# A change to a kernel

A Trainium2 kernel in raw Bass. Each change is traced through the code before it is run; then its result is given, and at the end why.

## The inputs

The reference program's inputs, by name, type and shape:

~~~text
L0_attn_x: float32 [8, 1024, 256]
L0_attn_w_qkva: float32 [768, 256]
L0_attn_gamma: float32 [256]
L0_ffn_router_w: float32 [256, 8]
L0_ffn_w0_kernel: float32 [8, 256, 1368]
L0_ffn_w1_kernel: float32 [8, 256, 1368]
L0_ffn_wo_kernel: float32 [8, 1368, 256]
~~~

## The kernel

This version passes the check below. Parts that the changes do not touch are left out, as marked.

~~~python
from contextlib import ExitStack
import numpy as np
import concourse.bass as bass
from concourse import mybir
F32 = mybir.dt.float32
F32R = mybir.dt.float32r
BF16 = mybir.dt.bfloat16
I32 = mybir.dt.int32
ALU = mybir.AluOpType
ACT = mybir.ActivationFunctionType
AXX = mybir.AxisListType.X
P = 128
# ... lines 13 to 32 left out
class Chain:
    def __init__(self, eng, sem, per):
        self.eng, self.sem, self.per = eng, sem, per
    def begin(self, turn, done=0):
        self.turn, self.n = turn, done
    def link(self, instruction):
        self.n += 1
        instruction.then_inc(self.sem, 1)
        wait(self.eng, self.sem, self.turn, self.per, self.n)
    def end(self):
        assert self.n == self.per, (self.n, self.per)
def lines(ap):
    return ap.rearrange("p (i q c) -> p q i c", q=4, c=4)
def build(nc, x_in, w_qkva, gamma_in, router_in, w0_in, w1_in, wo_in, out):
    G, S, D = x_in.shape
    E, _, H = w0_in.shape
    CAP = (2 * S // E + 3) // 4 * 4
    KD = D // P
    TILES = S // P
    HT = TILES // 2
    T = HT * P
    NCH = 3 * D // P
    HC = -(-H // P)
    SHORT = 8
# ... lines 57 to 62 stand in the diff
    PW = D // NB
    GT1, GT2, EX1, TOK, SRC = range(5)
    ESLOTS = G * CAP
    NSLOT = E * ESLOTS
    FT = ESLOTS // T
    FJ = T // P
    NTOK = G * S
    UCOL = 2 * KD * P
    WCOL = UCOL + D
    STAGES = 4
    XSLOTS = 3
    XG = TILES * D
    LEAD = 96
    AHEAD = 12
    assert (G, KD, TILES, FT, T, FJ) == (8, 2, 8, 4, 512, 4) and E * 16 <= P
    assert HF == P // 2 and 0 < HR and GATE_REST + HR <= P
    slots = nc.dram_tensor("slots", [NSLOT + 4 * S, REC], F32, kind="Internal").ap()
    x2_rows = [nc.dram_tensor(f"x2_rows{t}", [2 * S + 1, D], F32, kind="Internal").ap() for t in range(FT)]
    out_rows = out.rearrange("g s c -> (g s) c")
    with ExitStack() as ctx:
        def sb(name, shape, dt=F32):
            return ctx.enter_context(nc.sbuf_tensor(name, shape, dt))
        def sem(name):
            return ctx.enter_context(nc.semaphore(name))
        xring = sb("xring", [P, XSLOTS * XG])
        rows2 = sb("rows2", [P, 2, FJ, D])
        rows = sb("rows", [P, 2, TILES, D])
        sb("lead", [P, LEAD])
        xn = sb("xn", [P, HT, D])
        def ahead(name):
            sb(name + "_lead", [P, P - AHEAD - 4])
            tile = sb(name, [P, 2 * KD * T + 8], F32R)[:, 4:4 + 2 * KD * T]
            sb(name + "_tail", [P, AHEAD - 4])
            return tile.rearrange("p (b k t) -> p b k t", b=2, k=KD)
        xThi = ahead("xThi")
        xTlo = ahead("xTlo")
        wThi = sb("wThi", [P, KD, 3 * D], F32R)
        wTlo = sb("wTlo", [P, KD, 3 * D], F32R)
        sig = sb("sig", [P, KD, T])
        y = sb("y", [P, 2, KD, T])
        z = sb("z", [P, 2, KD, T])
        x2nT = sb("x2nT", [P, KD, T])
        whi = sb("whi", [P, HC, UCOL], F32R)
# ... lines 106 to 111 stand in the diff
        before = sb("before", [P, P], BF16)
        ones = sb("ones", [P, P], BF16)
        router = sb("router", [P, KD, E])
        gamma = sb("gamma", [P, KD])
        halves = sb("halves", [P, 2, HT])
        rank = sb("rank", [P, E])
        dump = sb("dump", [P, 2, 2 * TILES])
        tokid = sb("tokid", [P, TILES])
        expert_no = sb("expert_no", [P, 1])
        st1 = sb("st1", [P, 2, HT, 6])
        mv1 = sb("mv1", [P, 2, HT, 2])
        ve1 = sb("ve1", [P, 2, HT])
        sc1 = sb("sc1", [P, 2, 2, HT])
        nb1 = sb("nb1", [P, 2, 2, HT])
        st2 = sb("st2", [P, 2, HT, 6])
        mv2 = sb("mv2", [P, 2, HT, 2])
        ve2 = sb("ve2", [P, 2, HT])
        sc2 = sb("sc2", [P, 2, HT])
        nb2 = sb("nb2", [P, 2, HT])
        mx = sb("mx", [P, TILES])
# ... lines 132 to 145 left out
        part = sb("part", [P, FJ, D])
        gsel = sb("gsel", [P, 2, FJ])
        gslot = sb("gslot", [P, 2, FJ])
        records = sb("records", [P, RING, TILES, REC])
        slot_records = sb("slot_records", [P, FT, FJ, REC])
        fill = sb("fill", [P, 2, FJ, REC])
        zero = sb("zero", [P, D // P])
        wraw = rows[:, 0].rearrange("p j c -> p (j c)")[:, 0:NCH * D].rearrange("p (c d) -> p c d", c=NCH)
        ysb = xring[:, 0:2 * FJ * D].rearrange("p (b j c) -> p b j c", b=2, j=FJ)
        gel = sig
        hf = y[:, 0]
        value_low, value = y[0:HF, 1, 0, :], y[0:HF, 1, 1, :]
        def columns(hc):
            return P if hc != SHORT else HS
        def first_column(hc):
            return hc * P - (P - HS if hc > SHORT else 0)
# ... lines 162 to 164 left out
        pieces = rows[:, 0].rearrange("p j c -> p (j c)").rearrange("p (b j s c) -> p b j s c", b=2, j=FJ, s=NB)
        def moved(n):
            return 16 * NB * NB * ((n - FT) // 2 + 1)
        bank = [ctx.enter_context(nc.psum_tensor(f"bank{i}", [P, 512], F32)) for i in range(8)]
# ... lines 169 to 176 left out
        def in_drain(e, t):
            return e == 0 and t < 2
        KEPT = range(5, HC)
        SPARE = {5: 0, 6: 1, 7: 2}
        assert (HC, KEPT[-1], UCOL) == (11, 10, T)
        def final(e, t):
            return e == E - 1 and t == FT - 1
        def h_high(e, t, hc):
            if final(e, t) and hc in SPARE:
                return whi[:, SPARE[hc], :]
            return hhi[:, hc % 3, :]
        def h_low(e, t, hc):
            if final(e, t) and hc in SPARE:
                return wlo[:, SPARE[hc], :]
            return hlo[:, hc % 3, :]
# ... lines 192 to 194 left out
        def wq_part(w, n):
            return w[:, :, WQ_ORDER[n] * D:(WQ_ORDER[n] + 1) * D]
        def up_gate(e, t, hc):
            return bank[2] if (HC * t + hc) % 2 == 0 or in_drain(e, t) else bank[6]
        def up_value(e, t, hc):
            return bank[0] if e > 0 and (HC * t + hc) % 2 else bank[3]
        def y_half(e, t, j):
            if in_drain(e, t):
                return yb[j // 2][:, (j % 2) * D:(j % 2 + 1) * D]
            return yb[j][:, 0:D]
        def bank_user(e, t, hc):
            c = HC * t + hc
            return c - 1 if in_drain(e, t) or (e, t, hc) == (0, 2, 0) else c - 2
# ... lines 208 to 256 left out
        w_staged = [sem(f"w_staged{i}") for i in range(STAGES)]
        w_hi0 = sem("w_hi0")
        w_split0 = sem("w_split0")
        w_hi = sem("w_hi")
        w_split = sem("w_split")
        rows_loaded = [sem(f"rows_loaded{i}") for i in range(2)]
        rest_made = sem("rest_made")
# ... lines 264 to 277 left out
        h_lo = sem("h_lo")
        down = sem("down")
# ... lines 280 to 285 left out
        def xslot(g, h, j, n=1):
            at = (g.value % XSLOTS) * XG + (h * HT + j) * D
            return xring[:, bass.ds(at, n * D)]
# ... lines 289 to 296 left out
        def live(i, ahead):
            return 0 <= i.value + ahead < G
        def experts(eng, fn):
            for e in range(E):
                fn(e, e == E - 1)
        def weight_loads(sync, e, hc):
            n, at = columns(hc), first_column(hc)
            c = slice(at, at + n)
            s = hc % STAGES
            if hc == SHORT:
                order = "o (k p) h -> p (o k) h" if e == 0 else "o (p k) h -> p (o k) h"
                blocks = short_blocks(stage[:, s, 0:UCOL])
                for w, b, to, a, m in ((w0_in, 0, 0, 0, HF), (w1_in, 0, HF, HF, HR),
                                       (w0_in, 0, GATE_REST, HF, HR), (w1_in, KD, 0, 0, HF)):
                    sync.dma_start(blocks[:, b:b + KD, to:to + m],
                                   w[bass.ds(e, 1), :, at + a:at + a + m].rearrange(order, p=P)).then_inc(
                                       w_staged[s], 16)
            else:
                for k, w in enumerate((w0_in, w1_in)):
                    order = "o (k p) h -> p (o k) h" if e == 0 else "o (p k) h -> p (o k) h"
# ... lines 317 to 329 stand in the diff
        @block.sync
        def _(sync):
            def ring_half(g, h):
                at = (g.value % XSLOTS) * XG + h * HT * D
                return xring[:, bass.ds(at, HT * D)].rearrange("p (j c) -> p j c", j=HT)
            def load_x(g, h):
                if g.value >= XSLOTS:
                    wait(sync, x1_stored[h], g, 16, -16 * (XSLOTS - 1))
                    wait(sync, norm2, g, 2, -2 * XSLOTS + h + 1)
                wait(sync, x_loaded[h], g, 16, 0)
                sync.dma_start(
                    ring_half(g, h),
                    x_in[bass.ds(g.value, 1), h * T:(h + 1) * T, :].rearrange("o (j p) c -> p (o j) c", p=P),
                ).then_inc(x_loaded[h], 16)
            def store_x1(g, h):
                wait(sync, x1_done, g, 2, h + 1)
                wait(sync, x1_stored[h], g, 16, 0)
                sync.dma_start(
                    out[bass.ds(g.value, 1), h * T:(h + 1) * T, :].rearrange("o (j p) c -> p (o j) c", p=P),
                    ring_half(g, h),
                ).then_inc(x1_stored[h], 16)
            def first_weights(a, b):
                for hc in range(a, b):
                    sync.wait_ge(w_split0, chunk_before(hc) + 1)
                    weight_loads(sync, 0, hc)
            def store_x2(g, h):
                wait(sync, norm2, g, 2, h + 1)
                wait(sync, x2_stored[h], g, 16, 0)
                at = g.parity * S + h * T
                sync.dma_start(x2_rows[g.value // 2][at:at + T, :].rearrange("(j p) c -> p j c", p=P),
                               rows[:, g.parity, h * HT:(h + 1) * HT, :]).then_inc(x2_stored[h], 16)
            def empty_slots():
                tile_slots = slots[0:NSLOT, :].rearrange("(e t p j) c -> t p e (j c)", e=E, t=FT, j=FJ)
                for t in range(FT):
                    src = fill[:, t // 2, :, :].rearrange("p j c -> p (j c)")
                    sync.dma_start(tile_slots[t], src.unsqueeze(1).to_broadcast([P, E, FJ * REC])).then_inc(emptied, 16)
                    sync.dma_start(x2_rows[t][2 * S:2 * S + 1, :].rearrange("o (p c) -> p (o c)", p=P),
                                   zero[:, :]).then_inc(emptied, 16)
            def move_pieces(n):
                p = n % 2
                sync.wait_ge(rows_loaded[p], 16 * FJ * (n // 2 + 1))
# ... lines 371 to 385 left out
            for hc in range(STAGES):
# ... lines 387 to 397 left out
            def load_records(e, t):
# ... lines 399 to 404 left out
                src = slots[0:NSLOT, :].rearrange("(e s) c -> e s c", e=E)[bass.ds(e, 1), t * T:(t + 1) * T, :]
# ... lines 406 to 423 left out
            sync.wait_ge(w_split0, HC)
            def expert(e, last):
                for t in range(FT):
# ... lines 427 to 430 left out
                    if t == FT - 1 and not last:
                        for hc in range(HC):
                            sync.wait_ge(w_split, HC * e + HC + chunk_before(hc) + 1)
                            weight_loads(sync, e + 1, hc)
                            if hc == STAGES:
# ... lines 436 to 439 left out
            sync.wait_ge(added, 16 * FJ * FT * E)
        @block.gpsimd
        def _(pool):
# ... lines 443 to 456 left out
            pool.iota(fill[:, :, :, SRC].bitcast(I32), pattern=[[0, 2], [0, FJ]], base=2 * S, channel_multiplier=0)
# ... lines 458 to 460 left out
            pool.iota(fill[:, 0, :, TOK].bitcast(I32), pattern=[[1, FJ]], base=NTOK - T, channel_multiplier=FJ)
            pool.iota(fill[:, 1, :, TOK].bitcast(I32), pattern=[[1, FJ]], base=0,
                      channel_multiplier=FJ).then_inc(fill_made, 1)
# ... lines 464 to 487 left out
            def scatter(a, b):
                for n in range(a, b):
# ... lines 490 to 496 left out
                    for k in range(2):
                        pool.indirect_dma_start(
                            slots[:, :], bass.IndirectOffsetOnAxis(sloti[:, g.ring(RING), k, t:t + 1], 0),
                            records[:, g.ring(RING), t, :], None).then_inc(scattered[t // HT][g.parity], 16)
            def gather(e, t):
# ... lines 502 to 510 left out
                for j in range(FJ):
                    idx = slot_records[:, t, j, SRC:SRC + 1].bitcast(I32)
                    pool.indirect_dma_start(rows2[:, p, j, :], None, x2_rows[t][:, :],
                                            bass.IndirectOffsetOnAxis(idx, 0)).then_inc(rows_loaded[p], 16)
# ... lines 515 to 544 left out
            pool.wait_ge(rows_loaded[1], 16 * FJ)
# ... lines 546 to 550 left out
            def adds(e, t):
                for j in range(FJ):
                    pool.wait_ge(y_read, FT * FJ * e + FJ * t + j + 1 + FJ)
                    idx = slot_records[:, t, j, TOK:TOK + 1].bitcast(I32)
                    pool.indirect_dma_start(out_rows, bass.IndirectOffsetOnAxis(idx, 0),
                                            ysb[:, t % 2, j, :], None, compute_op=ALU.add).then_inc(added, 16)
                if not final(e, t):
                    pool.wait_ge(added, 16 * FJ * FT * e + 16 * FJ * (t + 1))
# ... lines 559 to 575 left out
        def _(act):
            act.sem_inc(y_read, FJ)
# ... lines 578 to 594 left out
            def split1(g, h):
                if g.value == 0:
                    act.wait_ge(consts_loaded, 32)
                wait(act, t1, g, 2, h + 1)
                for k in range(KD):
                    act.activation(xThi[:, h, k, :], tA[k][:, :], ACT.Copy, scale=gamma[:, k:k + 1]).then_inc(split_hi, 1)
            def normalise2(g, h):
                wait(act, fac2, g, 2, h + 1)
                wait(act, x2_stored[h], g, 16, -16)
                wait(act, t2, g, 2, h - 3)
                for j in range(HT):
                    last = act.activation(rows[:, g.parity, h * HT + j, :], xslot(g, h, j), ACT.Identity,
                                          bias=nb2[:, h, j:j + 1], scale=sc2[:, h, j:j + 1])
                last.then_inc(norm2, 1)
            def read_t2(g, h):
                wait(act, t2, g, 2, h + 1)
                wait(act, logits, g, 2, h)
                for k in range(KD):
                    act.activation(x2nT[:, k, :], tC[k][:, :], ACT.Copy).then_inc(x2nT_done, 1)
            def exponent(g):
                wait(act, shifted, g, 1, 1)
                act.activation(ex[:, :, :], dl[:, :, :], ACT.Exp).then_inc(exps, 1)
# ... lines 617 to 626 stand in the diff
                    act.activation(xThi[:, t % 2, k, :], tr[:, :], ACT.Copy).then_inc(fx_hi, 1)
                else:
                    act.wait_ge(turned, KD * FT * (e - 1) + KD * t + k + 1)
                    act.activation(xThi[:, t % 2, k, :], rowsT[:, k, :], ACT.Copy).then_inc(fx_hi, 1)
            def step(i):
                A, B, C, Dg = live(i, 1), live(i, 0), live(i, -1), live(i, -2)
                first = first_chunks.get(i.value, ())
                if i.value == -1:
                    normalise1(Turn(0), 0)
                    projection_weights(1)
                    split1(Turn(0), 0)
                    projection_weights(2)
                    normalise1(Turn(0), 1)
                    sigmoid(Turn(0), 0, 0)
                    first_weights(0)
                    return
                if B:
                    split1(i, 1)
                if B and i.value > 0:
                    sigmoid(i, 0, 0)
# ... lines 647 to 671 left out
                    normalise1(i.plus(1), 1)
                for hc in first:
                    first_weights(hc)
            pipeline(step)
            act.wait_ge(scan_done, 4 * G)
            def drain(t, hc):
                if (t, hc) == (0, 1):
                    exponent(before_last)
                if (t, hc) == (0, 7):
                    normalise2(last_group, 0)
                if (t, hc) == (0, 8):
                    read_t2(last_group, 0)
                if (t, hc) == (0, 9):
                    normalise2(last_group, 1)
                if (t, hc) == (0, 10):
                    read_t2(last_group, 1)
                if (t, hc) == (1, 1):
                    exponent(last_group)
            def next_weights(e, hc):
# ... lines 691 to 697 stand in the diff
                    for hc in range(HC):
                        n = columns(hc)
                        c = HC * t + hc
                        act.wait_ge(up0, HC * FT * e + c + 1)
                        if hc == SHORT:
                            act.activation(gel[0:HF, hc % 2, :], up_gate(e, t, hc)[0:HF, :], ACT.Gelu_apprx_tanh)
                            act.activation(gel[HF:n, hc % 2, :], up_gate(e, t, hc)[GATE_REST:GATE_REST + HR, :],
                                           ACT.Gelu_apprx_tanh).then_inc(gelu_done, 1)
                            act.wait_ge(up1, HC * FT * e + c + 1)
                            act.activation(value_low, up_value(e, t, hc)[HF:2 * HF, :], ACT.Copy).then_inc(low_copied, 1)
                        else:
                            act.activation(gel[0:n, hc % 2, :], up_gate(e, t, hc)[0:n, :],
                                           ACT.Gelu_apprx_tanh).then_inc(gelu_done, 1)
                        act.wait_ge(mul_done, HC * FT * e + c + 1 + FREE_MUL)
                        user = c - 3 if hc >= 3 else c - hc - HC + max(q for q in range(HC) if q % 3 == hc)
                        if final(e, t) and hc in KEPT:
# ... lines 714 to 719 stand in the diff
                        if e == 0:
                            drain(t, hc)
                        if fetch and hc >= 3:
                            next_weights(e, hc - 3)
                        if e > 0 and t == 0 and hc < 3:
                            next_weights(e - 1, HC - 3 + hc)
                    act.wait_ge(gate_done, FT * e + t + 1)
                    act.wait_ge(y_read, FJ * (FT * e + t + 1))
                    if final(e, t):
                        act.wait_ge(rows_free, FT * e + t + 1)
                    if (e, t) == (0, 0):
                        for h in range(2):
                            act.wait_ge(x1_stored[h], 16 * G)
                    for j in range(FJ):
                        if final(e, t):
                            act.wait_ge(final_rows, j + 1)
                        elif j == FJ - 1:
                            act.wait_ge(down, HC * FT * e + HC * (t + 1) + FREE_DOWN)
                        else:
                            filled = j // 2 * 2 + 2 if in_drain(e, t) else j + 1
                            act.wait_ge(rows_done, (FJ - 1) * (FT * e + t) + min(filled, FJ - 1))
                        if in_drain(e, t) or final(e, t):
                            if j == FJ // 2 and not final(e, t):
                                act.wait_ge(down, HC * FT * e + HC * (t + 1) + FREE_DOWN)
                            act.activation(ysb[:, t % 2, j, :], y_half(e, t, j), ACT.Copy,
                                           scale=gslot[:, t % 2, j:j + 1]).then_inc(y_read, 1)
                        else:
                            act.activation(part[:, j, :], yb[j][:, D:2 * D], ACT.Copy,
# ... lines 748 to 750 left out
        def _(dve):
            dve.sem_inc(w_split, HC)
# ... lines 753 to 756 left out
            MIN_VAR = LN_EPS * NORM_MIN ** 2 / D
# ... lines 758 to 771 left out
            def factors1(g):
                wait(dve, pow1, g, 1, 3)
                dve.scalar_tensor_tensor(out=nb1[:, g.parity], in0=mv1[:, :, :, 0], scalar=-1.0, in1=sc1[:, g.parity],
                                         op0=ALU.mult, op1=ALU.mult).then_inc(fac1, 1)
# ... lines 776 to 778 left out
            def factors_half(g, h):
                dve.wait_ge(pow1, 2 * g.value + h + 1)
                dve.scalar_tensor_tensor(out=nb1[:, g.parity, h, :], in0=mv1[:, h, :, 0], scalar=-1.0,
                                         in1=sc1[:, g.parity, h, :], op0=ALU.mult, op1=ALU.mult).then_inc(fac1, 1)
            def split1(g, h, k):
                wait(dve, split_hi, g, 4, 2 * h + k + 1)
                dve.scalar_tensor_tensor(out=xTlo[:, h, k, :], in0=tA[k][:, :], scalar=gamma[:, k:k + 1],
                                         in1=xThi[:, h, k, :].bitcast(F32), op0=ALU.mult,
                                         op1=ALU.subtract).then_inc(split_lo, 1)
            def scan(g, h, ch):
# ... lines 789 to 791 left out
                dve.tensor_tensor_scan(y[:, h, ch, :], sig[:, ch, :], pkv[:, :],
                                       0.0 if h == 0 else y[:, 0, ch, T - 1:T], ALU.mult, ALU.add).then_inc(scan_done, 1)
            def outputs(g, h, ch):
# ... lines 795 to 798 left out
                dve.tensor_tensor(z[:, h, ch, :], pq[:, :], y[:, h, ch, :], ALU.mult).then_inc(z_done, 1)
            def residual(g, h, m):
                wait(dve, back, g, 2, h + 1)
                at = xslot(g, h, 2 * m, 2)
                ins = dve.tensor_tensor(at, at, tC[m][:, :], ALU.add)
# ... lines 804 to 819 left out
            def factors2(g, h):
                wait(dve, pow2, g, 2, h + 1)
                dve.scalar_tensor_tensor(out=nb2[:, h, :], in0=mv2[:, h, :, 0], scalar=-1.0, in1=sc2[:, h, :],
                                         op0=ALU.mult, op1=ALU.mult).then_inc(fac2, 1)
# ... lines 824 to 833 left out
            def choice(g, n):
# ... lines 835 to 843 left out
                elif n == 1:
                    dve.tensor_tensor(dl[:, :, :], lg3, over_experts(mx[:, :]), ALU.subtract).then_inc(shifted, 1)
# ... lines 846 to 849 left out
                elif n == 4:
                    dve.tensor_tensor(raw[:, :, :], ex[:, :, :], over_experts(rs[:, :]), ALU.mult).then_inc(choose_chain, 1)
# ... lines 852 to 856 left out
                elif n in (7, 13):
                    dve.tensor_tensor(dl[:, :, :], eq[:, :, :], ranks, ALU.mult).then_inc(choose_chain, 1)
# ... lines 859 to 863 left out
                elif n == 10:
                    dve.scalar_tensor_tensor(out=flat(ex[:, :, :]), in0=flat(first_mask), scalar=0.0,
                                             in1=flat(raw[:, :, :]), op0=ALU.is_equal,
                                             op1=ALU.mult).then_inc(choose_chain, 1)
# ... lines 868 to 873 left out
            def placing(g, n):
# ... lines 875 to 879 left out
                elif n == 1:
                    dve.tensor_tensor(pos[:, 0, :, :], cum[:, 0, 0:TILES, :], first_mask, ALU.mult)
# ... lines 882 to 886 left out
                elif n == 3:
                    wait(dve, cum_read, g, 1, 1)
                    dve.tensor_tensor(pos[:, 1, :, :], pos[:, 1, :, :], second_mask, ALU.mult).then_inc(place_chain, 1)
# ... lines 890 to 893 left out
                elif n == 5:
# ... lines 895 to 897 left out
                    dve.scalar_tensor_tensor(out=row_gates, in0=psel[:, :, :], scalar=float(CAP), in1=gate[:, :, :],
                                             op0=ALU.is_lt, op1=ALU.mult).then_inc(place_chain, 1)
                elif n == 6:
                    dve.scalar_tensor_tensor(out=slotf[:, :, :], in0=top[:, :, :], scalar=-float(ESLOTS),
                                             in1=psel[:, :, :], op0=ALU.mult, op1=ALU.add).then_inc(place_chain, 1)
                elif n == 7:
                    wait(dve, place_chain, g, 7, 5)
                    dve.scalar_tensor_tensor(out=slotf[:, :, :].rearrange("p k t -> p (k t)"),
                                             in0=slotf[:, :, :].rearrange("p k t -> p (k t)"),
                                             scalar=float(E * ESLOTS + g.value * CAP), in1=dump[:, g.parity],
                                             op0=ALU.add, op1=ALU.subtract).then_inc(place_chain, 1)
                elif n == 8:
                    wait(dve, place_chain, g, 7, 6)
                    dve.scalar_tensor_tensor(out=slotf[:, :, :], in0=row_gates, scalar=0.0, in1=slotf[:, :, :],
                                             op0=ALU.not_equal, op1=ALU.mult).then_inc(place_chain, 1)
# ... lines 913 to 916 left out
                elif n == 10:
                    dve.tensor_scalar(row[:, :, EX1], top[:, 0, :], -1.0, float(E), ALU.mult, ALU.add)
# ... lines 919 to 921 left out
            def projection_weights(n):
# ... lines 923 to 928 left out
                dve.tensor_tensor(wq_part(wTlo, n), wq_raw(n), wq_part(wThi, n).bitcast(F32),
                                  ALU.subtract).then_inc(wq_lo, 1)
            def gates(e, t):
                dve.wait_ge(records_loaded[t], 16 * (e + 1))
                record = slot_records[:, t]
                dve.scalar_tensor_tensor(out=gsel[:, 0, :], in0=record[:, :, EX1], scalar=expert_no[:, :],
                                         in1=record[:, :, GT1], op0=ALU.is_equal, op1=ALU.mult)
                in_gate.begin(Turn(e), t)
                in_gate.link(dve.scalar_tensor_tensor(out=gsel[:, 1, :], in0=record[:, :, EX1],
                                                      scalar=expert_no[:, :], in1=record[:, :, GT2],
                                                      op0=ALU.not_equal, op1=ALU.mult))
                dve.tensor_tensor(gslot[:, t % 2, :], gsel[:, 0, :], gsel[:, 1, :], ALU.add).then_inc(gate_done, 1)
            def prepare(e, t, k):
                p = t % 2
                dve.wait_ge(fx_hi, KD * FT * e + KD * t + k + 1)
                dve.tensor_tensor(xTlo[:, p, k, :], tr[:, :] if e == 0 else rowsT[:, k, :],
                                  xThi[:, p, k, :].bitcast(F32), ALU.subtract).then_inc(fx_lo, 1)
            def turn_rows(e, t, k):
                n, p = FT * e + t, t % 2
# ... lines 948 to 953 stand in the diff
                                  ALU.subtract)
                if hc == SHORT:
                    high = short_blocks(whi[:, hc, :])[:, KD:2 * KD]
                    raw_value = short_blocks(stage[:, hc % STAGES, 0:UCOL])[:, KD:2 * KD]
                    dve.tensor_tensor(high[:, :, HF:2 * HF], raw_value[:, :, 0:HF], high[:, :, 0:HF].bitcast(F32),
                                      ALU.subtract)
# ... lines 960 to 967 stand in the diff
                variance_half(Turn(0), 0)
                factors_half(Turn(0), 0)
                projection_weights(0)
                statistics1(Turn(0), 1)
                spread1(Turn(0), 1)
                variance_half(Turn(0), 1)
                dve.wait_ge(consts_loaded, 32)
                for k in range(KD):
                    split1(Turn(0), 0, k)
                factors_half(Turn(0), 1)
                projection_weights(1)
                projection_weights(2)
                statistics1(Turn(1), 0)
                spread1(Turn(1), 0)
                variance_half(Turn(1), 0)
            def step(i):
                S, A, B, C, Dg = (live(i, n) for n in (2, 1, 0, -1, -2))
                first, ahead, back1, back2 = i.plus(2), i.plus(1), i.plus(-1), i.plus(-2)
                if C:
# ... lines 987 to 1124 left out
                    place(before_last, 0, 4)
                if (t, hc) == (0, 10):
                    place(before_last, 4, 12)
                if (t, hc) == (1, 0):
                    choose(last_group, 0, 2)
                if (t, hc) == (1, 2):
                    choose(last_group, 2, 9)
                if (t, hc) == (1, 3):
                    choose(last_group, 9, 16)
                if (t, hc) == (1, 5):
                    place(last_group, 0, 4)
                if (t, hc) == (1, 6):
                    place(last_group, 4, 12)
            def rows_out(e, t):
                dve.wait_ge(rows_free, FT * e + t + 1)
                for j in range(FJ):
                    dve.wait_ge(part_done, FJ * (FT * e + t - 2) + j + 1)
                    dve.scalar_tensor_tensor(out=ysb[:, t % 2, j, :], in0=y_half(e, t, j),
                                             scalar=gslot[:, t % 2, j:j + 1], in1=part[:, j, :],
                                             op0=ALU.mult, op1=ALU.add).then_inc(y_read, 1)
# ... lines 1145 to 1152 stand in the diff
                    for hc in range(HC):
                        n = columns(hc)
# ... lines 1155 to 1162 stand in the diff
                            dve.tensor_tensor(value, up_value(e, t, hc)[0:HF, :], value_low,
                                              ALU.add).then_inc(value_made, 1)
                            dve.wait_ge(value_made, FT * e + t + 1)
                            dve.tensor_tensor(hf[0:HF, hc % 2, :], value, gel[0:HF, hc % 2, :],
                                              ALU.mult).then_inc(mul_done, 1)
                        else:
# ... lines 1169 to 1176 stand in the diff
                            turn_rows(*divmod(FT * e + t + 1, FT), TURN.index(hc))
                        if hc == PREPARE[0] and t < FT - 1:
                            gates(e, t + 1)
                        elif hc == PREPARE[0] and not last:
                            in_gate.begin(Turn(e), FT)
                            in_gate.link(dve.tensor_scalar(expert_no[:, :], expert_no[:, :], 1.0, None, ALU.add))
                            gates(e + 1, 0)
                        if hc in PREPARE and (t < FT - 1 or not last):
                            prepare(*(e, t + 1) if t < FT - 1 else (e + 1, 0), PREPARE.index(hc))
                        if fetch and hc >= 3:
                            next_weights(e, hc - 3)
                        if e > 0 and t == 0 and hc < 3:
                            next_weights(e - 1, HC - 3 + hc)
                    if not (in_drain(e, t) or final(e, t)):
                        rows_out(e, t)
            experts(dve, expert)
        @block.tensor
        def _(pe):
            pe.sem_inc(down, FREE_DOWN)
            pe.wait_ge(consts_made, 1)
            PARTS = ((0, 0), (0, 1), (1, 0))
            PROJECTED = ((0, 0), (1, 0), (0, 1))
            def third(g, h, ch, part):
                n = 2 * h + ch
                if (g.value, n) == (0, 0):
                    pe.wait_ge(wq_lo, ("kv", "a", "q").index(part) + 1)
                if (g.value, n, part) == (0, 0, "kv"):
# ... lines 1204 to 1209 left out
                if part == "a":
                    wait(pe, sig_done, g, 4, n)
                    project(pa, 2, h, ch).then_inc(a_done, 1)
                elif part == "kv":
# ... lines 1214 to 1218 left out
            def project(dst, which, h, ch, parts=(0, 3)):
                cols = slice((which * KD + ch) * P, (which * KD + ch + 1) * P)
                for m in range(*parts):
                    wp, xp = PROJECTED[m]
                    for k in range(KD):
                        last = pe.matmul(lines(dst[:, :]), (wThi, wTlo)[wp][:, k, cols],
                                         lines((xThi, xTlo)[xp][:, h, k, :]),
# ... lines 1226 to 1239 left out
            def transpose_back(g, h):
# ... lines 1241 to 1245 left out
                for j in range(HT):
                    for k in range(KD):
                        at = (j % 2) * D + k * P
                        last = pe.transpose(tC[j // 2][:, at:at + P], z[:, h, k, j * P:(j + 1) * P], ident[:, :])
# ... lines 1250 to 1260 left out
            def route(g, h):
# ... lines 1262 to 1265 left out
                for j in range(HT):
                    for k in range(KD):
                        at = (h * HT + j) * E
                        last = pe.matmul(lg[:, at:at + E], x2nT[:, k, j * P:(j + 1) * P], router[:, k, :],
                                         start=k == 0, stop=k == KD - 1)
                last.then_inc(logits, 1)
            def count(g):
                wait(pe, masks, g, 1, 1)
                pe.matmul(cum, before[:, :], mask[:, :, :, :], start=True, stop=False)
                for t in range(TILES):
                    rest = TILES - t
                    last = pe.matmul(cum[:, :, t + 1:TILES + 1, :], ones[:, :],
                                     mask[:, :, t:t + 1, :].to_broadcast([P, 2, rest, E]),
# ... lines 1279 to 1287 left out
            def prepare(e, t, k):
# ... lines 1289 to 1291 left out
                if k == 0:
                    pe.wait_ge(rows_loaded[p], 16 * FJ * (t // 2 + 1))
                else:
                    pe.wait_ge(fx_lo, KD * FT * e + KD * t + k)
                for j in range(FJ):
# ... lines 1297 to 1363 left out
            pe.wait_ge(w_split0, HC)
            def up_chunk(e, t, hc):
                c = HC * t + hc
                if t == 0:
                    pe.wait_ge(w_split, HC * e + hc + 1)
# ... lines 1369 to 1371 left out
                if user in range(SHORT, HC * FT, HC):
                    pe.wait_ge(rest_made, FT * e + user // HC + 1)
# ... lines 1374 to 1379 left out
                n = P if hc != SHORT else GATE_REST + HR
                for m, (wp, xp) in enumerate(PARTS):
                    for k in range(KD):
                        at = k * P
                        last = pe.matmul(lines(up_gate(e, t, hc)[0:n, :]), (whi, wlo)[wp][:, hc, at:at + n],
                                         lines((xThi, xTlo)[xp][:, t % 2, k, :]),
                                         start=m == 0 and k == 0, stop=m == 2 and k == KD - 1)
                last.then_inc(up0, 1)
                if (e, t, hc) == (0, 0, 0):
                    pe.wait_ge(scan_done, 4 * G)
                else:
                    pe.wait_ge(mul_done, HC * FT * e + c + FREE_MUL - (1 if e > 1 or (e, c > 1) == (1, True) else 0))
                if hc == SHORT:
                    for xp, n in ((0, 2 * HF), (1, HF)):
                        for k in range(KD):
                            at = (KD + k) * P
                            last = pe.matmul(lines(up_value(e, t, hc)[0:n, :]), whi[:, hc, at:at + n],
                                             lines((xThi, xTlo)[xp][:, t % 2, k, :]),
                                             start=xp == 0 and k == 0, stop=xp == 1 and k == KD - 1,
                                             skip_group_check=True)
                    last.then_inc(up1, 1)
                    return
                for m, (wp, xp) in enumerate(PARTS):
                    for k in range(KD):
                        at = (KD + k) * P
                        last = pe.matmul(lines(up_value(e, t, hc)[:, :]), (whi, wlo)[wp][:, hc, at:at + P],
# ... lines 1406 to 1412 stand in the diff
                if in_drain(e, t) or final(e, t):
                    pe.matmul(lines(y_half(e, t, j)), high, lines(wo[0:n, hc, 0, :]),
                              start=hc == 0 and (final(e, t) or j % 2 == 0), stop=False, skip_group_check=True)
                    pe.matmul(lines(y_half(e, t, j)), high, lines(wo[0:n, hc, 1, :]),
                              start=False, stop=False, skip_group_check=True)
                else:
                    pe.matmul(lines(yb[j][:, :]), high, lines(wo[0:n, hc, :, :].rearrange("p s c -> p (s c)")),
                              start=hc == 0, stop=end, skip_group_check=True)
                return pe.matmul(lines(y_half(e, t, j)), low, lines(wo[0:n, hc, 0, :]),
                                 start=False, stop=end, skip_group_check=True)
            def down_chunk(e, t, hc):
                pe.wait_ge(h_lo, HC * FT * e + HC * t + hc + 1)
                if hc == 0:
                    pe.wait_ge(y_read, FT * FJ * e + FJ * t + FJ)
                if (e, t, hc) == (0, 0, 0):
# ... lines 1428 to 1433 stand in the diff
                        last.then_inc(rows_done, 1)
                last.then_inc(down, 1)
            def down_rows():
                e, t = E - 1, FT - 1
                done = HC * FT * e + HC * t
                pe.wait_ge(h_lo, done + HC - 1)
                for j, chunks in ((0, KEPT[:-1]), (1, KEPT[:2])):
                    for hc in chunks:
                        down_block(e, t, hc, j)
                pe.wait_ge(h_lo, done + HC)
                for j, chunks in enumerate((KEPT[-1:], KEPT[2:], KEPT, KEPT)):
                    for hc in chunks:
                        last = down_block(e, t, hc, j)
                    last.then_inc(final_rows, 1)
            def expert(e, last):
                for t in range(FT):
                    for hc in range(HC):
                        up_chunk(e, t, hc)
                        if hc in PREPARE and (t < FT - 1 or not last):
                            prepare(*(e, t + 1) if t < FT - 1 else (e + 1, 0), PREPARE.index(hc))
                        if e == 0:
                            drain(t, hc)
                        if hc >= 2 and not (final(e, t) and hc - 2 in KEPT):
                            down_chunk(e, t, hc - 2)
                    if final(e, t):
# ... lines 1459 to 1481 left out
~~~

## The check

Each version is built for the chip and then run in the instruction-level simulator with its race detector on. The run must end, and the outputs must be finite and agree with the reference within bounds. A version can fail by a data race, a semaphore race, a deadlock, NaN or inf, wrong values, a read of memory that it has not written, or a refusal by the build. The simulator fills memory that was never written with NaN and refuses most reads of bytes that still belong to an earlier tile.

## Change 1, to the kernel above

~~~diff
--- before.py
+++ after.py
@@ -57,6 +57,8 @@
     HS = H - (HC - 1) * P
     HF, HR = HS // 32 * 32, HS % 32
     GATE_REST = HF + 32
+    LOW, REST = HF, HF + 32
+    assert REST == (T // P - 1) * 32
     REC = 8
     RING = 4
     NB = P // 32
@@ -106,6 +108,8 @@
         wlo = sb("wlo", [P, HC, UCOL], F32R)
         wo = sb("wo", [P, HC, 2, D], F32R)
         stage = sb("stage", [P, STAGES, WCOL])
+        wo_rest = sb("wo_rest", [P, D], F32R)
+        h_rest = sb("h_rest", [P, P], F32R)
         hhi = sb("hhi", [P, 3, T], F32R)
         hlo = sb("hlo", [P, 3, T], F32R)
         ident = sb("ident", [P, P])
@@ -317,13 +321,15 @@
                     src = w[bass.ds(e, 1), :, c].rearrange(order, p=P)
                     dst = stage[:, s, k * KD * P:(k + 1) * KD * P].rearrange("p (k h) -> p k h", k=KD)[:, :, 0:n]
                     sync.dma_start(dst, src).then_inc(w_staged[s], 16)
-            sync.dma_start(stage[0:n, s, 2 * KD * P:WCOL],
-                           wo_in[bass.ds(e, 1), c, :].rearrange("o h m -> h (o m)")).then_inc(w_staged[s], 16)
+            for to, a, m in ((0, 0, HF), (LOW, 0, 32), (REST, HF, HR)) if hc == SHORT else ((0, 0, n),):
+                sync.dma_start(stage[to:to + m, s, UCOL:WCOL],
+                               wo_in[bass.ds(e, 1), at + a:at + a + m, :].rearrange("o h m -> h (o m)")).then_inc(
+                                   w_staged[s], 16)
         first_chunks = {-1: (0,), 0: (1, 2), 1: (3, 4), 2: (5, 6), 3: (7,), 4: (8,), 5: (9,), 6: (10,)}
         assert HC == 11
         def staged(eng, e, hc):
             s = hc % STAGES
-            loads = [5 if c == SHORT else 3 for c in range(s, HC, STAGES)]
+            loads = [7 if c == SHORT else 3 for c in range(s, HC, STAGES)]
             eng.wait_ge(w_staged[s], 16 * (sum(loads) * e + sum(loads[:hc // STAGES + 1])))
         def chunk_before(hc):
             return hc - STAGES if hc >= STAGES else max(c for c in range(HC) if c % STAGES == hc) - HC
@@ -617,10 +623,18 @@
             def projection_weights(n):
                 act.wait_ge(wq_t, n + 1)
                 act.activation(wq_part(wThi, n), wq_raw(n), ACT.Copy).then_inc(wq_hi, 1)
+            def high_out_weights(hc):
+                raw_out = stage[:, hc % STAGES, UCOL:WCOL]
+                if hc != SHORT:
+                    return act.activation(wo[:, hc, 0, :], raw_out, ACT.Copy)
+                n = REST + HR
+                act.activation(wo[0:n, hc, 0, :], raw_out[0:n, :], ACT.Copy)
+                act.activation(wo[LOW:REST, hc, 1, :], raw_out[32:HF, :], ACT.Copy)
+                return act.activation(wo[REST:n, hc, 1, :], raw_out[REST:n, :], ACT.Copy)
             def first_weights(hc):
                 staged(act, 0, hc)
                 act.activation(whi[:, hc, :], stage[:, hc % STAGES, 0:UCOL], ACT.Copy)
-                act.activation(wo[:, hc, 0, :], stage[:, hc % STAGES, UCOL:WCOL], ACT.Copy).then_inc(w_hi0, 1)
+                high_out_weights(hc).then_inc(w_hi0, 1)
             def prepare(e, t, k):
                 if e == 0:
                     act.wait_ge(ft, KD * t + k + 1)
@@ -691,7 +705,7 @@
                 staged(act, e + 1, hc)
                 act.wait_ge(down, HC * FT * e + HC * (FT - 1) + hc + 1 + FREE_DOWN)
                 act.activation(whi[:, hc, :], stage[:, hc % STAGES, 0:UCOL], ACT.Copy)
-                act.activation(wo[:, hc, 0, :], stage[:, hc % STAGES, UCOL:WCOL], ACT.Copy).then_inc(w_hi, 1)
+                high_out_weights(hc).then_inc(w_hi, 1)
             def expert(e, last):
                 for t in range(FT):
                     fetch = t == FT - 1 and not last
@@ -714,6 +728,12 @@
                             user = c - 6
                         if not (final(e, t) and hc in SPARE):
                             act.wait_ge(down, HC * FT * e + user + 1 + FREE_DOWN)
+                        if hc == SHORT:
+                            for j in range(FJ):
+                                act.activation(h_rest[32 * j:32 * j + HR, :],
+                                               hf[REST:REST + HR, hc % 2, j * P:(j + 1) * P], ACT.Copy)
+                            act.activation(h_low(e, t, hc)[0:HF, :], hf[0:HF, hc % 2, :], ACT.Copy)
+                            n = REST + HR
                         act.activation(h_high(e, t, hc)[0:n, :], hf[0:n, hc % 2, :], ACT.Copy).then_inc(h_hi, 1)
                         if hc in PREPARE and (t < FT - 1 or not last):
                             prepare(*(e, t + 1) if t < FT - 1 else (e + 1, 0), PREPARE.index(hc))
@@ -948,6 +968,14 @@
                 dve.wait_ge(pieces_moved[p], moved(n))
                 blocks = pieces[:, p].rearrange("p j s c -> p (j s c)").rearrange("p (n i k) -> p k n i", i=32, k=KD)
                 dve.transpose(rowsT[:, k, :].rearrange("p (n i) -> p n i", i=32), blocks[:, k]).then_inc(turned, 1)
+            def low_out_weights(hc):
+                raw_out, high = stage[:, hc % STAGES, UCOL:WCOL], wo[:, hc, 0, :].bitcast(F32)
+                if hc != SHORT:
+                    return dve.tensor_tensor(wo[:, hc, 1, :], raw_out, high, ALU.subtract)
+                rest = slice(REST, REST + HR)
+                for j in range(FJ):
+                    dve.tensor_tensor(wo_rest[32 * j:32 * j + HR, :], raw_out[rest, :], high[rest, :], ALU.subtract)
+                return dve.tensor_tensor(wo[0:HF, hc, 1, :], raw_out[0:HF, :], high[0:HF, :], ALU.subtract)
             def low_weights(hc):
                 n = UCOL if hc != SHORT else KD * P
                 dve.tensor_tensor(wlo[:, hc, 0:n], stage[:, hc % STAGES, 0:n], whi[:, hc, 0:n].bitcast(F32),
@@ -960,8 +988,7 @@
             def first_weights(hc):
                 dve.wait_ge(w_hi0, hc + 1)
                 low_weights(hc)
-                dve.tensor_tensor(wo[:, hc, 1, :], stage[:, hc % STAGES, UCOL:WCOL], wo[:, hc, 0, :].bitcast(F32),
-                                   ALU.subtract).then_inc(w_split0, 1)
+                low_out_weights(hc).then_inc(w_split0, 1)
             def first_steps():
                 statistics1(Turn(0), 0)
                 spread1(Turn(0), 0)
@@ -1145,8 +1172,7 @@
             def next_weights(e, hc):
                 dve.wait_ge(w_hi, HC * e + hc + 1)
                 low_weights(hc)
-                dve.tensor_tensor(wo[:, hc, 1, :], stage[:, hc % STAGES, UCOL:WCOL], wo[:, hc, 0, :].bitcast(F32),
-                                  ALU.subtract).then_inc(w_split, 1)
+                low_out_weights(hc).then_inc(w_split, 1)
             def expert(e, last):
                 for t in range(FT):
                     fetch = t == FT - 1 and not last
@@ -1155,8 +1181,8 @@
                         c = HC * t + hc
                         dve.wait_ge(gelu_done, HC * FT * e + c + 1)
                         if hc == SHORT:
-                            dve.tensor_tensor(hf[HF:n, hc % 2, :], up_gate(e, t, hc)[HF:n, :], gel[HF:n, hc % 2, :],
-                                              ALU.mult).then_inc(rest_made, 1)
+                            dve.tensor_tensor(hf[REST:REST + HR, hc % 2, :], up_gate(e, t, hc)[HF:n, :],
+                                              gel[HF:n, hc % 2, :], ALU.mult).then_inc(rest_made, 1)
                         dve.wait_ge(up1, HC * FT * e + c + 1)
                         if hc == SHORT:
                             dve.wait_ge(low_copied, FT * e + t + 1)
@@ -1169,8 +1195,16 @@
                             dve.tensor_tensor(hf[0:n, hc % 2, :], up_value(e, t, hc)[0:n, :], gel[0:n, hc % 2, :],
                                               ALU.mult).then_inc(mul_done, 1)
                         dve.wait_ge(h_hi, HC * FT * e + c + 1)
-                        dve.tensor_tensor(h_low(e, t, hc)[0:n, :], hf[0:n, hc % 2, :], h_high(e, t, hc)[0:n, :].bitcast(F32),
-                                          ALU.subtract).then_inc(h_lo, 1)
+                        high, low = h_high(e, t, hc), h_low(e, t, hc)
+                        if hc == SHORT:
+                            for to, a, m in ((low[LOW:REST], 32, 32), (low[REST:REST + HR], REST, HR),
+                                             (high[LOW:REST], 0, 32)):
+                                split = dve.tensor_tensor(to, hf[a:a + m, hc % 2, :], high[a:a + m].bitcast(F32),
+                                                          ALU.subtract)
+                            split.then_inc(h_lo, 1)
+                        else:
+                            dve.tensor_tensor(low[0:n, :], hf[0:n, hc % 2, :], high[0:n, :].bitcast(F32),
+                                              ALU.subtract).then_inc(h_lo, 1)
                         if e == 0:
                             drain(t, hc)
                         if hc in TURN and FT <= FT * e + t + 1 < E * FT:
@@ -1406,7 +1440,23 @@
                                          lines((xThi, xTlo)[xp][:, t % 2, k, :]),
                                          start=m == 0 and k == 0, stop=m == 2 and k == KD - 1)
                 last.then_inc(up1, 1)
+            def down_rest(e, t, j):
+                if in_drain(e, t) or final(e, t):
+                    rest, high = slice(REST, REST + HR), h_high(e, t, SHORT)[REST:REST + HR, j * P:(j + 1) * P]
+                else:
+                    rest, high = slice(32 * j, 32 * j + HR), h_rest[32 * j:32 * j + HR, :]
+                return pe.matmul(lines(y_half(e, t, j)), high, lines(wo_rest[rest, :]), start=False, stop=False,
+                                 skip_group_check=True)
+            def down_short(e, t, j):
+                n = REST + HR
+                for h, part in ((h_high, 0), (h_low, 1)):
+                    last = pe.matmul(lines(y_half(e, t, j)), h(e, t, SHORT)[0:n, j * P:(j + 1) * P],
+                                     lines(wo[0:n, SHORT, part, :]), start=False, stop=False, skip_group_check=True)
+                return last
             def down_block(e, t, hc, j):
+                if hc == SHORT:
+                    down_short(e, t, j)
+                    return down_rest(e, t, j)
                 n = columns(hc)
                 high, low = (h(e, t, hc)[0:n, j * P:(j + 1) * P] for h in (h_high, h_low))
                 end = hc == HC - 1
@@ -1428,6 +1478,13 @@
                     pe.wait_ge(z_done, 4 * G)
                 if (e, t, hc) == (0, 2, 0):
                     pe.wait_ge(cum_read, G)
+                if hc == SHORT and not (in_drain(e, t) or final(e, t)):
+                    for j in range(FJ):
+                        down_short(e, t, j)
+                    for j in range(FJ):
+                        last = down_rest(e, t, j)
+                    last.then_inc(down, 1)
+                    return
                 for j in range(FJ):
                     last = down_block(e, t, hc, j)
                     if hc == HC - 1 and j < FJ - 1:
~~~

### Trace

1. The hunks in order.
 - Constants LOW, REST and an assert.
 - New SBUF tiles wo_rest [128, 256] and h_rest [128, 128], both F32R.
 - The SHORT `wo` load becomes three DMAs into stage rows; `staged` counts 7 rather than 5.
 - ACT `high_out_weights` fills wo part 0, and two row ranges of part 1 for SHORT; it is used in first_weights and next_weights.
 - ACT for SHORT writes h_rest, h_low[0:HF] and h_high[0:REST+HR].
 - DVE `low_out_weights` fills wo_rest and wo[0:HF, SHORT, 1]; it is used in both weight paths.
 - The DVE rest product goes to hf[REST:REST+HR]; the SHORT split becomes three subtractions.
 - PE gains down_rest and down_short; down_block and down_chunk branch on SHORT.

2. Constants. HF = 64 by `HF == P // 2`, so LOW = 64 and REST = 96. `T // P - 1` is 3, and 3*32 = 96, so the assert holds. `GATE_REST + HR <= P` bounds REST + HR by 128, because GATE_REST is also HF + 32. HR is at most 31, so a 32-row block holds it.

3. Loads. For SHORT the triples are (0, 0, 64), (64, 0, 32), (96, 64, HR). Stage rows 0-63 hold wo rows 0-63, rows 64-95 hold rows 0-31 again, and rows 96 on hold the rest. Every row in 0:96+HR is written, and the new reader takes `raw_out[0:n]` with n = REST + HR, so no unwritten row is read. The increments are 4 up loads + 3 = 7, matching `7 if c == SHORT`. Slot 0 carries chunks 0, 4, 8: 3+3+7 = 13 loads per expert, and chunk 8 of expert 0 waits for 208. The sync queue reloads a slot only after the earlier chunk's w_split0 or w_split, so no later DMA fills the count early. That closes the count.

4. Does the algebra still cover all products? h_high rows: 0-63 high; 64-95 low of rows 0-31; 96+ high rest. wo part 0: 0-63 high; 64-95 high of rows 0-31; 96+ high rest. h_low rows: 0-63 high again (the ACT copy); 64-95 low of rows 32-63; 96+ low rest. wo part 1: 0-63 low; 64-95 from `raw_out[32:HF]`, high of rows 32-63; 96+ high rest. The two matmuls give high*high, low*high and high*low for 64 rows, plus high*high and low*high for the rest. down_rest adds the rest's high*wo_low. All three products appear once.

5. Who writes hf rows 64-95 before ACT copies `hf[0:n]` with n = 96+HR? Chunk 8 uses hf slot 0; its rest product writes 96 on and its main product 0-63. Rows 64-95 still hold chunk 6, written by `hf[0:n, hc % 2, :]` with n = 128 in the same tile. They are finite and ordered by mul_done. ACT's copy of them into h_high[64:96] is replaced by the DVE's third subtraction, `(high[LOW:REST], 0, 32)`, after `dve.wait_ge(h_hi, ...)`. The stale values never reach PE, because down waits h_lo.

6. Is the DVE triple legal and ordered? Inputs of each entry start together: 32 and 32, 96 and 96, 0 and 0. The Trainium skill on the Vector engine warns about two SBUF inputs starting in different quadrants; that is not met here. Only the outputs shift. The third write touches high[64:96], which none of the three inputs reads (32:64, 96:96+HR, 0:32). The rest product reads PSUM rows 64 on and gel rows 64 on, and writes row 96 on. In low_out_weights both inputs start at 96, and outputs at 0, 32, 64, 96. One PSUM input per instruction holds.

7. Can ACT overwrite h_rest or hlo while PE still reads? For chunk 8 `user = c - 3`, or c - 6 in the final tile, and 8 is not in SPARE, so ACT waits for `down` of chunk 5 or 2 of the same tile. PE issues the previous tile's SHORT down earlier, and matmuls complete in program order. With hlo slot 2, chunk 5 was the last user in an ordinary tile, chunk 2 in the final one. Before h_hi all ACT writes are issued, including h_rest; DVE waits h_hi, PE waits h_lo. Both sides close.

8. wo and wo_rest reuse. ACT's next_weights waits `down` for chunk hc of the last tile. For hc = 8 that increment follows the last down_rest, so wo parts 0 and 1 and wo_rest are free. DVE writes wo_rest after w_hi. `w_split` fires on the last DVE instruction, after the wo_rest writes; PE's up_chunk waits for it at t = 0 before chunk 8's down. The chunk 8 fetch falls at (e+1, t = 0, hc = 0), via `HC - 3 + hc`. wo part 1 has two writers, ACT on rows 64 on and DVE on 0-63, which are disjoint rows. Closed.

9. PSUM. Ordinary tiles: j = 0..3 use row tiles 0, 32, 64, 96 in yb[0] to yb[3], each `yb[j][:, 0:D]`, so concurrent row tiles write different banks. The PSUM page warns of two different row tiles in one bank; within one tile (e, t) that would need two j to share a bank, and only in_drain does. There rest is `slice(REST, REST + HR)` for all j, one row tile, with full-row matmuls between successive rest matmuls. Operands lhsT and rhs start at the same partition each time. `start=False, stop=False` is right because SHORT is neither hc 0 nor 10; the last chunk still closes. The D:2D half was begun by chunk 0 and receives other chunks, so `part` still reads written data.

10. Final tile and counts. down_rows calls down_block for 8, which uses h_high rows 96 on; hhi slot 2 is kept since 9 and 10 take slots 0 and 1. In the early return `down` rises once, and rows_done belongs to hc 10 only. No semaphore count besides w_staged changes, and no wait was removed.

11. Space. The new tiles add 1024 + 512 = 1536 bytes per partition. Printed large tiles through router come to about 198 KB; part, records and small tiles bring it near 208 KB against about 208 KiB. The left-out declarations prevent an exact total, so a small build risk stays.

12. Weighing. No fault follows from the printed lines. The riskiest access is the ACT copy of hf[64:96] and its replacement in h_high, closed by chunk 6's full-row write and by the h_hi and h_lo chain; second is the row-tiled down_rest, closed by one bank per j. The residual doubt is space. The forecast is a pass.

Verdict before the run: it passes the check (chance of passing: 79 in 100).

### Result

The version passed the check.

## Why change 1 passed

A near version failed with a data race:

~~~text
PsumBankConflict: PSUM bank conflict (core 0): PE WRITE(bank4) and the earlier PE WRITE(bank4) both use PSUM bank 4, partitions 0-31, and nothing orders them: the earlier instruction is PE instruction #1410 and engine PE is only synchronized with PE instructions through #1367. PSUM collision: two Tensor Engine matmuls from different row tiles (stationary operands at SBUF partitions 0 and 32, tiling mode 32x128) write the same PSUM bank quadrant (partitions 0-127 and 0-127) without ordering. The PE array runs different row tiles of one tiling mode concurrently; on trn2 this is NRT error 1004 (PSUM_COLLISION) at 4 or more fp32 columns per matmul and silently wrong sums at 1-2 columns.
[cut]
~~~

From that version to this one:

~~~diff
--- before.py
+++ after.py
@@ -59,4 +59,5 @@
     GATE_REST = HF + 32
     LOW, REST = HF, HF + 32
+    assert REST == (T // P - 1) * 32
     REC = 8
     RING = 4
@@ -1199,7 +1200,7 @@
                             for to, a, m in ((low[LOW:REST], 32, 32), (low[REST:REST + HR], REST, HR),
                                              (high[LOW:REST], 0, 32)):
-                                last = dve.tensor_tensor(to, hf[a:a + m, hc % 2, :], high[a:a + m].bitcast(F32),
-                                                         ALU.subtract)
-                            last.then_inc(h_lo, 1)
+                                split = dve.tensor_tensor(to, hf[a:a + m, hc % 2, :], high[a:a + m].bitcast(F32),
+                                                          ALU.subtract)
+                            split.then_inc(h_lo, 1)
                         else:
                             dve.tensor_tensor(low[0:n, :], hf[0:n, hc % 2, :], high[0:n, :].bitcast(F32),
@@ -1441,7 +1442,10 @@
                 last.then_inc(up1, 1)
             def down_rest(e, t, j):
-                rest = slice(32 * j, 32 * j + HR)
-                return pe.matmul(lines(y_half(e, t, j)), h_rest[rest, :], lines(wo_rest[rest, :]), start=False,
-                                 stop=False, skip_group_check=True)
+                if in_drain(e, t) or final(e, t):
+                    rest, high = slice(REST, REST + HR), h_high(e, t, SHORT)[REST:REST + HR, j * P:(j + 1) * P]
+                else:
+                    rest, high = slice(32 * j, 32 * j + HR), h_rest[32 * j:32 * j + HR, :]
+                return pe.matmul(lines(y_half(e, t, j)), high, lines(wo_rest[rest, :]), start=False, stop=False,
+                                 skip_group_check=True)
             def down_short(e, t, j):
                 n = REST + HR
@@ -1475,5 +1479,5 @@
                 if (e, t, hc) == (0, 2, 0):
                     pe.wait_ge(cum_read, G)
-                if hc == SHORT and not in_drain(e, t):
+                if hc == SHORT and not (in_drain(e, t) or final(e, t)):
                     for j in range(FJ):
                         down_short(e, t, j)
~~~

The riskiest place is the rest product of the short chunk. `down_rest` uses row tiles at partitions 0, 32, 64 and 96 for j = 0 to 3, while `y_half` in the drain returns `yb[j // 2]`, so two j share one bank. The rule, from the message and the PSUM and Tensor engine pages: matmuls from different row tiles of one tiling mode may run at once and must not write the same bank quadrant without ordering.

This version keeps it with `if in_drain(e, t) or final(e, t):`, which takes `slice(REST, REST + HR)` for every j there, one row tile at 96. Elsewhere j has its own `yb[j]`, so four row tiles meet four banks.

The near version used `slice(32 * j, 32 * j + HR)` everywhere. Its message names PE writes to bank 4 with stationary operands at partitions 0 and 32, mode 32x128, hence j = 0 and j = 1; likely in the drain, where these two share `yb[0]`. The part of it printed here does not name the source lines. The near version's in-drain branch already went through `down_block`, so a full-row `down_short` stood between; those matmuls did not count as ordering for the detector. The renaming of `last` to `split` mends a separate fault, which this message does not report: in the near version the name overwrote the parameter `last` of the Vector engine's `expert`.

The assert fixes REST at block 3, so wo_rest's fourth copy sits where the single tile reads.

The trace in hindsight. The forecast was right; step 9 decided it, by one row tile where banks are shared and one bank per j elsewhere. Step 9's words "with full-row matmuls between successive rest matmuls" lend no protection in the detector: in the near version such matmuls stood between too, and the conflict was still reported. Step 9 is not false, since its main reason was the single row tile.

Step 7 says "Before h_hi all ACT writes are issued"; its order rests on completion of the last ACT instruction standing for the earlier ones, which the ACT queue's FIFO supports. The pass settles the space doubt of step 11 for the build; its total near 208 KB was a guess over left-out declarations. Whether the chip agrees is not run.

To carry over. When small-K matmuls are moved to different 32-row tiles, list the PSUM bank each one writes in every mode of the kernel; two row tiles may not share a bank quadrant unless something orders them.
